# A change to a kernel

A Trainium2 kernel in Tile for eight cores. Each change is traced through the code before it is run; then its result is given, and at the end why.

## The inputs

From the reference program:

~~~python
kernel_name = 'mk_seq_postln_d1_jaxref_r4_25c299'
_drawn_inputs = setup_float32
def setup_float32(seed: int=0):
    np.random.seed(seed)
    _w = jnp.asarray
    def _L0_attn_setup():
        import jax, jax.numpy as jnp
        import numpy as np
        EPS = 1.1920929e-07
        NUM_HEADS = 16
        SOFTCAP = 50.0
        def rms_norm(x):
            return x * jax.lax.rsqrt(jnp.mean(x * x, axis=-1, keepdims=True) + EPS)
        key = jax.random.key(0)
        ks = jax.random.split(key, 5)
        B, S, D = (2, 512, 256)
        x = jax.random.normal(ks[0], (B, S, D), dtype=jnp.float32)
        w_q = jax.random.normal(ks[1], (D, D), dtype=jnp.float32) * 0.02
        w_k = jax.random.normal(ks[2], (D, D), dtype=jnp.float32) * 0.02
        w_v = jax.random.normal(ks[3], (D, D), dtype=jnp.float32) * 0.02
        w_o = jax.random.normal(ks[4], (D, D), dtype=jnp.float32) * 0.02
        return {'x': x, 'w_q': w_q, 'w_k': w_k, 'w_v': w_v, 'w_o': w_o}
    _L0_attn_in = _L0_attn_setup()
    def _L0_ffn_setup():
        import jax, jax.numpy as jnp
        import numpy as np
        EMB = 256
        FF = 4 * EMB
        def _ternary(w):
            scale = jnp.maximum(jnp.mean(jnp.abs(w)), 1e-08)
            w_t = jnp.clip(jnp.round(w / scale), -1.0, 1.0)
            return w + jax.lax.stop_gradient(w_t - w)
        key = jax.random.key(0)
        kx, k1, k2, kb1, kb2 = jax.random.split(key, 5)
        x = jax.random.normal(kx, (4, 512, EMB), dtype=jnp.float32)
        lim1 = 1.0 / np.sqrt(EMB)
        lim2 = 1.0 / np.sqrt(FF)
        W1 = jax.random.uniform(k1, (FF, EMB), jnp.float32, -lim1, lim1)
        b1 = jax.random.uniform(kb1, (FF,), jnp.float32, -lim1, lim1)
        W2 = jax.random.uniform(k2, (EMB, FF), jnp.float32, -lim2, lim2)
        b2 = jax.random.uniform(kb2, (EMB,), jnp.float32, -lim2, lim2)
        return {'x': x, 'W1': W1, 'b1': b1, 'W2': W2, 'b2': b2}
    _L0_ffn_in = _L0_ffn_setup()
    _d = {'L0_attn_x': _L0_attn_in['x'], 'L0_attn_w_q': _L0_attn_in['w_q'], 'L0_attn_w_k': _L0_attn_in['w_k'], 'L0_attn_w_v': _L0_attn_in['w_v'], 'L0_attn_w_o': _L0_attn_in['w_o'], 'L0_ffn_W1': _L0_ffn_in['W1'], 'L0_ffn_b1': _L0_ffn_in['b1'], 'L0_ffn_W2': _L0_ffn_in['W2'], 'L0_ffn_b2': _L0_ffn_in['b2']}
    _x0 = _d['L0_attn_x']
    _d['L0_attn_x'] = jax.random.normal(jax.random.fold_in(jax.random.key(0), 1), (4, 1024, 256), dtype=_x0.dtype)
    del _x0
    return _d
def setup_float32(seed=0):
    import zlib
    import numpy as np
    out = dict(_drawn_inputs(seed))
    spreads = {}
    factors = {'L0_attn_w_q': 5.643,
     'L0_attn_w_k': 5.554,
     'L0_attn_w_v': 4.208,
     'L0_attn_w_o': 4.227,
     'L0_ffn_b1': 23.418,
     'L0_ffn_b2': 64.0}
    for name, (base, spread) in spreads.items():
        noise = np.random.default_rng([zlib.crc32(name.encode()), seed]).standard_normal(out[name].shape)
        drawn = base * np.exp(spread * noise) if base else spread * noise
        out[name] = jnp.asarray(drawn.astype(out[name].dtype))
    for name, factor in factors.items():
        out[name] = (out[name] * factor).astype(out[name].dtype)
    return out
def setup_inputs():
    return {k: jnp.asarray(v).astype(jnp.bfloat16) for k, v in setup_float32(0).items()}
~~~

## The kernel

This version passes the check below. Parts that the changes do not touch are left out, as marked.

~~~python
import math
import numpy as np
import ml_dtypes
import concourse.bass as bass
import concourse.tile as tile
from concourse import mybir
from concourse.libnrt import logical_to_physical_core_id, PhysicalAddress
from concourse.replica_groups import get_dma_mask_from_physical
BF = mybir.dt.bfloat16
F32 = mybir.dt.float32
F16 = mybir.dt.float16
ALU = mybir.AluOpType
ACT = mybir.ActivationFunctionType
AX = mybir.AxisListType
S = 1024
D = 256
NQ = 512
EPS_RMS = 1.1920929e-07
EPS_LN = 1e-5
CAP = 50.0
SHIFT = 4.0
# ... lines 22 to 27 stand in the diff
    p = np.arange(128)
    b16 = (p[:, None] // 16 == p[None, :] // 16) / 16.0
    sel = np.zeros((4, 128, 128))
    for j in range(4):
        for i in range(16):
            for e in range(2):
                sel[e, 32 * j + i, 32 * j + 16 * e + i] = 1
                sel[2 + e, 32 * j + 16 + i, 32 * j + 16 * e + i] = 1
# ... lines 36 to 41 stand in the diff
    b = np.concatenate([b16, *seen, sel[0], sel[1], sel[2], sel[3]], axis=1)
    hide = np.concatenate([-4.0 * (np.arange(256)[None, :] > 2 * p[:, None] + r) for r in range(2)], axis=1)
    return b.astype(ml_dtypes.bfloat16), par.astype(np.float32), hide.astype(ml_dtypes.bfloat16)
def _plan(t):
    full = []
    for c in range(t):
        for j in range(4):
# ... lines 49 to 68 stand in the diff
    out = outs[0]
    pid = nc.partition_id()
    par_r = pid % 2
    cb, cp, hide = _consts()
    cb_d = nc.inline_tensor(cb, name="const_b")
# ... lines 74 to 76 left out
    with ExitStack() as ctx, tc.manual_schedule():
        cst = ctx.enter_context(tc.sbuf_pool(name="cst", bufs=1))
        big = ctx.enter_context(tc.sbuf_pool(name="big", bufs=1))
        wk = ctx.enter_context(tc.sbuf_pool(name="wk", bufs=2))
        ident_t = cst.tile([128, 128], BF, name="ident_t")
        warm = cst.tile([128, 512], BF, name="warm")
        eps_r = cst.tile([128, 1], F32, name="eps_r")
        shift = cst.tile([128, 1], F32, name="shift")
        mhalf = cst.tile([128, 1], F32, name="mhalf")
        junk = cst.tile([128, 1], F32, name="junk")
        nc.gpsimd.memset(eps_r[:], EPS_RMS)
        nc.vector.memset(warm[:], 0.0)
        nc.gpsimd.memset(ident_t[:], 1.0)
# ... lines 90 to 96 stand in the diff
        xb = big.tile([128, 8, D], BF, name="xb")
        xv = x[0].rearrange("(k p) d -> p k d", p=128)
        wq = big.tile([128, 2, D], BF, name="wq")
        wkk = big.tile([128, 2, D], BF, name="wkk")
        wv = big.tile([128, 2, D], BF, name="wv")
        wo = big.tile([128, 2, D], BF, name="wo")
        w1tn = big.tile([128, 2, 2048], BF, name="w1tn")
        w1 = w1tn[:, 0, :].rearrange("p (t d) -> p t d", t=8)
        w2 = big.tile([128, 2, FF], BF, name="w2")
        xq = big.tile([128, 4, D], BF, name="xq")
# ... lines 107 to 110 left out
        nc.sync.dma_start(out=c_b[:], in_=cb_d[:])
        nc.sync.dma_start(out=c_p[:], in_=cp_d[:])
        nc.sync.dma_start(out=wv[:], in_=ins["L0_attn_w_v"].rearrange("(t p) d -> p t d", p=128))
        nc.sync.dma_start(out=xq[:].unsqueeze(2), in_=x[0].rearrange("(t p two) d -> p t two d", p=128, two=2)[:, :, bass.ds(par_r, 1), :])
        nc.sync.dma_start(out=wo[:], in_=ins["L0_attn_w_o"].rearrange("(t p) d -> p t d", p=128))
        nc.sync.dma_start(out=w1, in_=ins["L0_ffn_W1"].rearrange("(t p) d -> p t d", p=128))
        nc.sync.dma_start(out=w2[:], in_=ins["L0_ffn_W2"].rearrange("(t p) f -> p t f", p=128))
        nc.sync.dma_start(out=c_h[:].unsqueeze(1), in_=hide_d[:].rearrange("p (two k) -> p two k", two=2)[:, bass.ds(par_r, 1), :])
        nc.scalar.activation(out=junk[:], in_=eps_r[:], func=ACT.Abs_reciprocal_sqrt)
        b1 = cst.tile([128, FF], BF, name="b1")
        b1c = cst.tile([8, 128], BF, name="b1c")
        b1T = cst.tile([128, 8], F32, name="b1T")
        b2 = cst.tile([128, D], BF, name="b2")
        ones_f = cst.tile([128, 128], F32, name="ones_f")
# ... lines 125 to 134 stand in the diff
        nc.sync.dma_start(out=b1[0:1, :], in_=ins["L0_ffn_b1"].rearrange("(o f) -> o f", o=1))
        nc.sync.dma_start(out=b1c[:], in_=ins["L0_ffn_b1"].rearrange("(t p) -> t p", p=128))
        nc.sync.dma_start(out=b2[:], in_=ins["L0_ffn_b2"].rearrange("(o f) -> o f", o=1).to_broadcast([128, D]))
        recv = [big.tile([128, 8, D], BF, name=f"recv{t}") for t in range(4)]
        cc = ctx.enter_context(tc.collective(
            replica_groups=[list(range(8))], shared_outs=[r[:] for r in recv], sems=4))
        xT = big.tile([128, 2, S], BF, name="xT")
        wqT = big.tile([128, 2, D], BF, name="wqT")
        wkT = big.tile([128, 2, D], BF, name="wkT")
        wvT = big.tile([128, 2, D], BF, name="wvT")
        woT = big.tile([128, 2, D], BF, name="woT")
        kT = big.tile([128, 2, S], BF, name="kT")
# ... lines 147 to 155 stand in the diff
                ps = bank(BF, 1024, tag, bufs)
                for t in range(2):
                    for kt in range(2):
                        nc.tensor.transpose(ps[:, kt * 256 + t * 128: kt * 256 + t * 128 + 128],
                                            w[:, t, kt * 128:(kt + 1) * 128], ident)
                nc.vector.tensor_copy(out=wT[:], in_=ps[:, 0:512].rearrange("p (k d) -> p k d", k=2))
            def transpose_x(half):
                for kt in range(2):
                    ps = bank(BF, 1024)
                    for bk in range(4):
                        nc.tensor.transpose(ps[:, bk * 128:(bk + 1) * 128], xb[:, half * 4 + bk, kt * 128:(kt + 1) * 128], ident)
                    nc.vector.tensor_copy(out=xT[:, kt, half * 512:(half + 1) * 512], in_=ps[:, 0:512])
            wps = bank(F32, 512)
# ... lines 169 to 172 left out
            xTq = xT[:].rearrange("p k (i two) -> p k i two", two=2)
            def project(u):
                kind, T, half = u["kind"], u["T"], u["half"]
                ps = u["ps"] = bank(F32, 512, u["tag"], u["bufs"])
                for kt in range(2):
                    if kind == "k":
                        nc.tensor.matmul(ps[:], wkT[:, kt, T * 128:(T + 1) * 128], xT[:, kt, half * 512:(half + 1) * 512],
                                         start=kt == 0, stop=kt == 1)
                if kind == "q":
                    for Tq in range(2):
                        for kt in range(2):
                            rhs = xTq[:, kt, half * 256:(half + 1) * 256, bass.ds(par_r, 1)].rearrange("p i o -> p (i o)")
                            nc.tensor.matmul(ps[:, 256 * Tq:256 * Tq + 256], wqT[:, kt, Tq * 128:(Tq + 1) * 128], rhs,
                                             start=kt == 0, stop=kt == 1)
                u["sq"] = prow.tile([128, 512], BF, name="sq")
                nc.scalar.activation(out=u["sq"][:], in_=ps[:], func=ACT.Square)
            def norm(u):
                kind, T, half, ps = u["kind"], u["T"], u["half"], u["ps"]
                ms = bank(F32, 512, u["tag"], u["bufs"])
                nc.tensor.matmul(ms[:], b16, u["sq"][:], start=True, stop=True)
                rs = prow.tile([128, 512], F32, name="rs")
                nc.scalar.activation(out=rs[:], in_=ms[:], func=ACT.Abs_reciprocal_sqrt, bias=eps_r[:])
# ... lines 195 to 204 stand in the diff
                                            in1=rs[:].rearrange("p (t i) -> p t i", t=2), op=ALU.mult)
                    for e in range(2):
                        nc.vector.tensor_scalar(out=qx[e][:, :, half * 256:(half + 1) * 256], in0=dst,
                                                scalar1=c_p[:, e:e + 1], scalar2=None, op0=ALU.mult)
            units = [dict(kind=k, T=T, half=h, tag="bank", bufs=6)
                     for k, T, h in (("k", 0, 0), ("k", 1, 0), ("q", 0, 0), ("q", 0, 1))]
            units[-1].update(tag="late", bufs=2)
# ... lines 212 to 215 left out
            norm(units[0])
            project(units[2])
            norm(units[1])
            project(units[3])
            norm(units[2])
# ... lines 221 to 227 stand in the diff
            for t in range(2):
                for kt in range(2):
                    nc.tensor.transpose(ps[:, kt * 256 + t * 128: kt * 256 + t * 128 + 128],
                                        wv[:, t, kt * 128:(kt + 1) * 128], ident)
            nc.vector.tensor_copy(out=wvT[:], in_=ps[:, 0:512].rearrange("p (k d) -> p k d", k=2))
        spare = big.tile([128, S], F32, name="spare")
        sq = big.tile([128, 2, S], mybir.dt.int16, name="sq")
        late = [dict(T=0, rs=sq[:, 1, :].bitcast(BF).rearrange("p (two c) -> p two c", two=2)),
                dict(T=1, rs=spare[:, 512:1024].bitcast(BF).rearrange("p (two c) -> p two c", two=2))]
        def late_project(u):
            ps = psum.tile([128, 512], F32, name="m", tag="m", bufs=2)
# ... lines 239 to 247 stand in the diff
            ms = psum.tile([128, 512], F32, name="m", tag="m", bufs=2)
            for i, u in enumerate(us):
                for b in range(4):
                    at = 32 * i + 8 * b
                    nc.tensor.matmul(ms[:, at:at + 8], u["sq"][:, 128 * b:128 * b + 128], b16.rearrange("p (h i) -> p h i", i=16)[:, :, 0],
                                     start=True, stop=True)
            half, y, t = [wk.tile([128, 32 * len(us)], F32, name=f"root{i}", bufs=1) for i in range(3)]
            I32 = mybir.dt.int32
            nc.vector.tensor_scalar(out=half[:], in0=ms[:, 0:32 * len(us)], scalar1=EPS_RMS, scalar2=None, op0=ALU.add)
            nc.vector.tensor_scalar(out=t[:].bitcast(I32), in0=half[:].bitcast(I32), scalar1=1, scalar2=None, op0=ALU.logical_shift_right)
            nc.vector.tensor_scalar(out=y[:].bitcast(I32), in0=t[:].bitcast(I32), scalar1=-1, scalar2=0x5F3759DF, op0=ALU.mult, op1=ALU.add)
            eng = nc.gpsimd
            eng.tensor_scalar(out=half[:], in0=half[:], scalar1=-0.5, scalar2=None, op0=ALU.mult)
            for _ in range(2):
                eng.tensor_tensor(out=t[:], in0=half[:], in1=y[:], op=ALU.mult)
                eng.tensor_tensor(out=t[:], in0=t[:], in1=y[:], op=ALU.mult)
                eng.tensor_scalar(out=t[:], in0=t[:], scalar1=1.5, scalar2=None, op0=ALU.add)
                eng.tensor_tensor(out=y[:], in0=t[:], in1=y[:], op=ALU.mult)
            parts = [wk.tile([128, 32 * len(us)], BF, name=f"part{i}", bufs=1) for i in range(2)]
            eng.tensor_copy(out=parts[0][:], in_=y[:])
            eng.tensor_tensor(out=parts[1][:], in0=y[:], in1=parts[0][:], op=ALU.subtract)
            for part in range(2):
                eng.tensor_copy(out=us[0]["rs"][:, part, :].rearrange("p (h i) -> p h i", i=16),
                                in_=parts[part][:].unsqueeze(2).to_broadcast([128, 32, 16]))
            push(urgent, 5, late_norm, us[0])
        def late_norm(u):
            T, raw = u["T"], u["raw"]
            rs = psum.tile([128, 512], F32, name="m", tag="m", bufs=2)
            for b in range(4):
                for part in range(2):
                    nc.tensor.matmul(rs[:, 128 * b:128 * b + 128], u["rs"][:, part, 128 * b:128 * b + 128], ident,
                                     start=part == 0, stop=part == 1)
# ... lines 280 to 289 stand in the diff
        w2T = big.tile([128, 8, D], BF, name="w2T")
        def values(kb2):
            ps = psum.tile([128, 512], F32, name="v", tag="m", bufs=2)
            for u in range(2):
                kb = kb2 * 2 + u
                for kt in range(2):
                    nc.tensor.matmul(ps[:, u * 256:(u + 1) * 256], xT[:, kt, kb * 128:(kb + 1) * 128],
# ... lines 297 to 302 stand in the diff
                    in_=vaug[0:64, 2 * kb2:2 * kb2 + 2].rearrange("p k (h e) i -> p k h e i", e=2)[:, :, :, e, :])
        def wo_weights():
            ps = psum.tile([128, 1024], BF, name="m", tag="m", bufs=2)
            for t in range(2):
                for kt in range(2):
                    nc.tensor.transpose(ps[:, kt * 256 + t * 128: kt * 256 + t * 128 + 128],
                                        wo[:, t, kt * 128:(kt + 1) * 128], ident)
            nc.tensor.transpose(ps[:, 512:520], b1c[:], ident[0:8, 0:8])
            nc.vector.tensor_copy(out=woT[:], in_=ps[:, 0:512].rearrange("p (k d) -> p k d", k=2))
            nc.vector.tensor_copy(out=b1T[:], in_=ps[:, 512:520])
        def ternary(w, tn, nm):
            flat = w.rearrange("p a b -> p (a b)")
            sums = cst.tile([128, 4], F32, name=f"sum{nm}")
            tot = cst.tile([128, 1], F32, name=f"tot{nm}")
            thr = cst.tile([128, 3], F32, name=f"thr{nm}")
            def absolute(pc):
                nc.vector.tensor_reduce(out=sums[:, pc:pc + 1], in_=flat[:, pc * 512:(pc + 1) * 512], axis=AX.X, op=ALU.add,
                                        apply_absolute_value=True)
            def total():
                nc.vector.tensor_reduce(out=tot[:], in_=sums[:], axis=AX.X, op=ALU.add)
            def threshold():
                pt = psum.tile([128, 512], F32, name="m", tag="m", bufs=2)
                nc.tensor.matmul(pt[:, 0:1], ones_f[:], tot[:], start=True, stop=True)
                nc.vector.tensor_scalar(out=thr[:, 0:1], in0=pt[:, 0:1], scalar1=1.0 / (FF * D), scalar2=1e-8, op0=ALU.mult, op1=ALU.max)
                nc.vector.tensor_scalar(out=thr[:, 1:2], in0=thr[:, 0:1], scalar1=0.5, scalar2=None, op0=ALU.mult)
                nc.vector.tensor_scalar(out=thr[:, 2:3], in0=thr[:, 0:1], scalar1=-0.5, scalar2=None, op0=ALU.mult)
            def cut(pc):
                sl = slice(pc * 512, (pc + 1) * 512)
                neg = wk.tile([128, 512], BF, name="neg")
# ... lines 332 to 341 left out
        def w2_transpose(t2, f4):
            t2v = t2.rearrange("p (t f) -> p t f", t=2)
            ps = psum.tile([128, 1024], BF, name="m", tag="m", bufs=2)
            for u in range(4):
                for ot in range(2):
# ... lines 347 to 353 stand in the diff
            c = Tile()
            c.t = t
            c.plan = _plan(t)
            c.acc = [None, None]
            c.evs = [None, None]
            c.left = 2 * [sum(len(bank) for _, g in c.plan for _, bank in g)]
            c.seen = set()
            c.yT = [big.tile([128, 2, 128], BF, name=f"yT{t}{T}") for T in range(2)]
            c.zT = wk.tile([128, 2, 128], BF, name="zT", bufs=4)
            c.h = wk.tile([128, 8, 128], F32, name="h", bufs=3) if t != ORDER[-1] else None
            c.hT = wk.tile([128, 8, 128], BF, name="hT", bufs=4)
# ... lines 365 to 368 left out
            pass
        def scores(g):
            sc = g.sc = psum.tile([128, 2, 512], F32, name="sc", tag="sc", bufs=2)
            for i in range(len(g.banks[0][1])):
# ... lines 373 to 383 stand in the diff
            n = g.cols * len(g.banks)
            g.at = st.size
            st.size += n
            nc.scalar.activation(out=st.th[:, g.at:g.at + n].rearrange("p (b w) -> p b w", w=g.cols),
# ... lines 388 to 405 stand in the diff
                if out and len(out[-1]) == 1 and out[-1][0].T == g.T and out[-1][0].c is g.c and out[-1][0].cols == g.cols \
                        and not {j for j, _ in out[-1][0].banks} & {j for j, _ in g.banks}:
                    out[-1].append(g)
                else:
                    out.append([g])
            return out
        def pv(groups):
            for pair in pairs(groups):
                c, T = pair[0].c, pair[0].T
                if c.acc[T] is None:
                    c.acc[T] = psum.tile([128, 2, 256], F32, name="acc", tag="acc", bufs=2)
                acc = c.acc[T]
                for i in range(len(pair[0].banks[0][1])):
                    for g, b, j, bank in [(g, b, j, bank) for g in pair for b, (j, bank) in enumerate(g.banks)]:
                        e, kb, col, q0, w, shared = bank[i]
                        h = 8 * T + 2 * j + e
# ... lines 422 to 430 stand in the diff
                    nc.vector.tensor_copy(out=ev[:], in_=acc[:, :, 0:128])
                    if c.t != ORDER[-1] or T == 0:
                        push(on_pe, 2, normalize, c, T)
        def normalize(c, T):
            ev = c.evs[T]
            yl = psum.tile([128, 2, 128], F32, name="m", tag="m", bufs=2)
            for k in (1, 0):
                for e in range(2):
                    nc.tensor.matmul(yl[:, k, :], selv[:, 2 * k + e, :], ev[:, e, :], start=e == 0, stop=e == 1)
            rl = wk.tile([128, 128], F32, name="rl")
            nc.vector.reciprocal(out=rl[:], in_=yl[:, 1, :])
            nc.vector.tensor_tensor(out=c.yT[T][:, 0, :], in0=yl[:, 0, :], in1=rl[:], op=ALU.mult)
            if T == 1:
                push(on_pe, 2, attn_out, c)
        unsafe = []
        drm = ctx.enter_context(tc.tile_pool(name="drm", bufs=1, space=bass.MemoryType.DRAM))
        flag = cst.tile([1, 1], mybir.dt.int32, name="flag")
        DECIDERS = [mybir.EngineType.PE, mybir.EngineType.Pool]
        def check(i):
            src = (qf[:].rearrange("p a b -> p (a b)"), kT[:, 0, :], kT[:, 1, :])[i]
            eng = nc.vector if i else nc.gpsimd
            eng.tensor_tensor(out=sq[:, min(i, 1), :].bitcast(BF), in0=src, in1=src, op=ALU.mult)
            if i:
                nc.vector.tensor_tensor(out=sq[:, 0, :], in0=sq[:, 0, :], in1=sq[:, 1, :], op=ALU.max)
            if i == 1:
                push(urgent, 1, check, 2)
            if i < 2:
                return
            n = S // 2
            while n:
                nc.gpsimd.tensor_tensor(out=sq[:, 0, 0:n], in0=sq[:, 0, 0:n], in1=sq[:, 0, n:2 * n], op=ALU.max)
                n //= 2
            most = cst.tile([1, 1], F32, name="most")
            nc.gpsimd.tensor_reduce(out=most[:], in_=sq[:, 0, 0:1].bitcast(BF), axis=AX.C, op=ALU.max)
            nc.gpsimd.tensor_scalar(out=flag[:], in0=most[:], scalar1=LIMIT, scalar2=None, op0=ALU.is_gt)
            push(on_pe, 5, decide)
        def decide():
            unsafe.append(nc.values_load(flag[0:1, 0:1], engines=DECIDERS, min_val=0, max_val=1))
            unsafe.append(slots[0])
# ... lines 470 to 472 left out
        def exact():
# ... lines 474 to 478 left out
            num = big.tile([128, 2], F32, name="num")
            kv = xb[:].rearrange("p a b -> p (a b)")
            prod = w1tn[:].rearrange("p a b -> p (a b)").bitcast(F32)
            qb = big.tile([128, 16], BF, name="qb")
            u = spare
            w = big.tile([128, 256], F32, name="we")
            y = big.tile([128, 16], F32, name="y16")
            ye = big.tile([128, D], BF, name="ye")
            yt = big.tile([128, 128], BF, name="yt")
            pool.memset(num[:, 0:1], math.e)
            pool.memset(num[:, 1:2], -1.0)
            pool.dma_start(out=qd[:].rearrange("(T p) i -> p T i", p=128), in_=qf[:])
            pool.dma_start(out=kd[:].rearrange("(T p) i -> p T i", p=128), in_=kT[:])
            for kb in range(8):
                pool.dma_start(out=vd[:, kb * 128:(kb + 1) * 128, :].rearrange("h p d -> p h d"), in_=vaug[:, kb, :, 0:16])
# ... lines 494 to 497 left out
            def add(a, b):
                pool.tensor_tensor(out=a, in0=a, in1=b, op=ALU.add)
            def larger(a, b):
                pool.tensor_tensor(out=a, in0=a, in1=b, op=ALU.subtract)
                pool.tensor_scalar(out=a, in0=a, scalar1=0.0, scalar2=None, op0=ALU.max)
                add(a, b)
            def power(buf):
                pool.tensor_tensor(out=buf, in0=num[:, 0:1].to_broadcast([128, 128]), in1=buf, op=ALU.pow)
            for c in tiles:
                for h in range(16):
                    pool.dma_start(out=qb[:], in_=qd[16 * h:16 * h + 16, 128 * c.t:128 * c.t + 128].rearrange("d i -> i d"))
                    blocks = [u[:, 128 * b:128 * b + 128] for b in range(2 * c.t + 2)]
                    for b, ub in enumerate(blocks):
                        kb = kv.rearrange("p (d k) -> p d k", d=16)
                        pd = prod.rearrange("p (d k) -> p d k", d=16)
                        pool.dma_start(out=kb, in_=kd[16 * h:16 * h + 16, 128 * b:128 * b + 128].unsqueeze(0).to_broadcast([128, 16, 128]))
                        pool.tensor_tensor(out=pd, in0=kb, in1=qb[:].unsqueeze(2).to_broadcast([128, 16, 128]), op=ALU.mult)
                        fold(pd, 16, add)
                        pool.tensor_scalar(out=ub, in0=pd[:, 0], scalar1=2.0 / (4.0 * CAP), scalar2=None, op0=ALU.mult)
                        power(ub)
                        pool.tensor_scalar(out=ub, in0=ub, scalar1=1.0, scalar2=None, op0=ALU.add)
                        pool.tensor_tensor(out=ub, in0=ub, in1=num[:, 1:2].to_broadcast([128, 128]), op=ALU.pow)
                        pool.tensor_scalar(out=ub, in0=ub, scalar1=-2.0, scalar2=1.0, op0=ALU.mult, op1=ALU.add)
                    pool.tensor_tensor(out=u[:, 256 * c.t:256 * c.t + 256], in0=u[:, 256 * c.t:256 * c.t + 256], in1=c_h[:], op=ALU.add)
# ... lines 522 to 526 left out
                    for b, ub in enumerate(blocks):
                        pool.tensor_scalar(out=ub, in0=ub, scalar1=w[:, 0:1], scalar2=CAP, op0=ALU.subtract, op1=ALU.mult)
                        power(ub)
                        if b:
                            pool.tensor_tensor(out=den, in0=den, in1=ub, op=ALU.add)
# ... lines 532 to 535 left out
                        pool.dma_start(out=vb, in_=vd[h, 128 * b:128 * b + 128, :].unsqueeze(0).to_broadcast([128, 128, 16]))
                        pool.tensor_tensor(out=pd, in0=vb, in1=ub.unsqueeze(2).to_broadcast([128, 128, 16]), op=ALU.mult)
                        fold(pd, 128, add)
                        if b:
                            pool.tensor_tensor(out=y[:], in0=y[:], in1=pd[:, 0], op=ALU.add)
                        else:
                            pool.tensor_copy(out=y[:], in_=pd[:, 0])
                    fold(den, 128, add)
                    pool.tensor_tensor(out=w[:, 128:129], in0=w[:, 128:129], in1=num[:, 1:2], op=ALU.pow)
                    pool.tensor_scalar(out=ye[:, 16 * h:16 * h + 16], in0=y[:], scalar1=w[:, 128:129], scalar2=None, op0=ALU.mult)
# ... lines 546 to 550 left out
        def moments(src):
            st = wk.tile([128, 6], F32, name="st", bufs=4)
            nc.vector.bn_stats(out=st[:], in_=src)
            return st
        def spread(st):
            mv = wk.tile([128, 2], F32, name="mv", bufs=4)
            ve = wk.tile([128, 1], F32, name="ve", bufs=4)
            rstd = wk.tile([128, 1], F32, name="rstd", bufs=4)
            nc.vector.bn_aggr(out=mv[:], in_=st[:])
            nc.vector.tensor_scalar(out=ve[:], in0=mv[:, 1:2], scalar1=EPS_LN, scalar2=None, op0=ALU.add)
            nc.gpsimd.tensor_tensor(out=rstd[:], in0=ve[:], in1=mhalf[:], op=ALU.pow)
            return mv, rstd
        def project_out(c, halves):
            if 0 in halves:
                c.wops = psum.tile([128, 512], F32, name="m", tag="m", bufs=2)
            for J in halves:
                nc.tensor.matmul(c.wops[:, 0:256], c.yT[J][:, bass.ds(unsafe[0], 1), :].rearrange("p o q -> p (o q)"), woT[:, J, :],
                                 start=J == 0, stop=J == 1)
        def attn_out(c):
# ... lines 570 to 573 left out
            c.st = moments(c.r[:])
            if c is not cz:
                c.st = spread(c.st)
                push(on_dve, 1, normed_rows, c)
        def normed_rows(c):
            mv, rstd = c.st
            c.zb = wk.tile([128, 256], BF, name="zb", bufs=3)
            nc.vector.tensor_scalar(out=c.zb[:], in0=c.r[:], scalar1=mv[:, 0:1], scalar2=rstd[:], op0=ALU.subtract, op1=ALU.mult)
            c.z = wk.tile([128, 256], F32, name="z", bufs=4)
            if c is not cz:
                nc.gpsimd.tensor_scalar(out=c.z[:], in0=c.r[:], scalar1=mv[:, 0:1], scalar2=rstd[:], op0=ALU.subtract, op1=ALU.mult)
            push(on_pe, 1, turned_rows, c)
        def turned_rows(c):
# ... lines 587 to 590 left out
            if c is not cz:
                nc.gpsimd.tensor_tensor(out=c.z[:], in0=c.z[:], in1=b2[:], op=ALU.add)
                push(on_pe, 1, hidden, c, 0)
                push(on_pe, 2, hidden, c, 4)
# ... lines 595 to 603 left out
        def hidden(c, f):
            hp = psum.tile([128, 4, 128], F32, name="m", tag="m", bufs=2)
            up(hp, c, f)
            nc.vector.tensor_tensor(out=c.h[:, f:f + 4, :], in0=hp[:], in1=b1T[:, f:f + 4].unsqueeze(2).to_broadcast([128, 4, 128]),
                                    op=ALU.add)
# ... lines 609 to 611 left out
        def residual(fp, c):
            c.r2 = wk.tile([128, 256], F32, name="r2", bufs=4)
            nc.vector.tensor_tensor(out=c.r2[:], in0=fp, in1=c.z[:], op=ALU.add)
        def result(c):
            mv, rstd = c.scale
            c.ob = big.tile([128, D], BF, name=f"ob{c.t}")
            nc.vector.tensor_scalar(out=c.ob[:], in0=c.r2[:], scalar1=mv[:, 0:1], scalar2=rstd[:], op0=ALU.subtract, op1=ALU.mult)
        def ship(cs):
            for arm in tc.SwitchCoreId([mybir.EngineType.Pool, mybir.EngineType.SP], n=256):
# ... lines 621 to 628 left out
                if rank == 0:
                    if ca in cs:
                        cc.wait_entry_barrier(synchronizes=[r[:] for r in recv])
                    for c in cs:
                        nc.gpsimd.tensor_copy(out=recv[c.t][:, 0, :], in_=c.ob[:])
                        cc.wait_inc(cc.sems[c.t], 56, acquire=[recv[c.t][:]])
                        ov = out[:, 256 * c.t:256 * (c.t + 1), :].rearrange("b (p two) d -> p b (two d)", two=2)
                        rv = recv[c.t][:].rearrange("p (b two) d -> p b (two d)", two=2)
                        nc.sync.dma_start(out=ov, in_=rv)
        slots = [0]
        on_pe, on_dve, urgent = [], [], []
        def push(queue, delay, f, *a):
            queue.append((slots[0] + delay, f, a))
        def slot(last=False):
            slots[0] += 1
            for queue in (urgent, on_dve, on_pe) + ((on_pe,) if slots[0] >= 26 and last else ()):
                for i, (ready, f, a) in enumerate(queue):
                    if ready <= slots[0] and (f is not hidden or weights_done) and (f is not attn_out or unsafe and slots[0] > unsafe[1] + 2) \
                            and (f is not decide or weights_done):
# ... lines 648 to 650 left out
        weights_done = []
        def weight_chain(w, tn, nm, transposes, then):
            absolute, total, threshold, cut = ternary(w, tn, nm)
            def sums(pc):
                absolute(pc)
                if pc < 3:
                    push(on_dve, 1, sums, pc + 1)
                else:
                    total()
                    push(on_pe, 5 if nm == "1" else 1, limit)
            def limit():
                threshold()
                push(on_dve, 1, cuts, 0)
            def cuts(pc):
                cut(pc)
                if pc < 3:
                    push(on_dve, 1, cuts, pc + 1)
                else:
                    push(on_pe, 1, turn, 0)
            def turn(k):
                transposes(tn, k)
                if k == 0:
                    push(on_pe, 1, turn, 1)
                else:
                    then()
            push(on_dve, 3, sums, 0)
        push(on_pe, 1, turn_wv)
        for kb2 in range(4):
            push(on_pe, (3, 5, 12, 22)[kb2], values, kb2)
        for i, u in enumerate(late):
# ... lines 681 to 689 stand in the diff
            for T in range(2):
                for cols, banks in c.plan:
                    g = Group()
                    g.c, g.T, g.cols, g.banks = c, T, cols, banks
                    groups.append(g)
        steps = []
        for i, g in enumerate(groups):
            n = g.cols * len(g.banks)
            if i in (0, 2, len(groups) - 2) or steps[-1].cols + n > 3072:
                st = Step()
                st.groups, st.cols, st.size, st.th = [], 0, 0, None
# ... lines 701 to 706 stand in the diff
            n = len(st.groups)
            before = pairs(before)
            for i, g in enumerate(st.groups):
                tanh(g, st)
                if todo:
# ... lines 712 to 715 left out
        scores(groups[0])
        scores(groups[1])
        for g in steps[0].groups:
            tanh(g, steps[0])
            scores(todo.pop(0))
        ca, cb, cd, cz = tiles
        for k, st in enumerate(steps):
            before = steps[k - 1].groups if k else []
            if k + 1 < len(steps):
                advance(steps[k + 1], before)
            else:
                while on_pe or on_dve or urgent:
                    slot()
                hp = [psum.tile([128, 2, 128], F32, name=f"hp{f}", tag=tag, bufs=2) for f, tag in ((0, "sc"), (1, "acc"))]
                fpa = psum.tile([128, 256], F32, name="fpa", tag="sc", bufs=2)
# ... lines 731 to 736 left out
            exps(st)
        pv(steps[-1].groups)
# ... lines 739 to 742 left out
        hp.append(psum.tile([128, 4, 128], F32, name="hp2", tag="acc", bufs=2))
# ... lines 744 to 750 left out
        cz.st = spread(cz.st)
# ... lines 752 to 755 left out
        fpd = psum.tile([128, 256], F32, name="fpd", tag="sc", bufs=2)
        down(fpd[:], cd, 0)
        normed_rows(cz)
        mv, rstd = cz.st
        off = wk.tile([128, 1], F32, name="off")
        nc.vector.scalar_tensor_tensor(out=off[:], in0=mv[:, 0:1], scalar=-1.0, in1=rstd[:], op0=ALU.mult, op1=ALU.mult)
# ... lines 762 to 767 left out
        st = moments(cb.r2[:])
        residual(fpd[:], cd)
        cb.scale = spread(st)
# ... lines 771 to 777 left out
        hp.append(psum.tile([128, 2, 128], F32, name="hp3", tag="m", bufs=2))
# ... lines 779 to 789 left out
~~~

## The check

Each version is built for the chip and then run in the instruction-level simulator with its race detector on. The run must end, and the outputs must be finite and agree with the reference within bounds. A version can fail by a data race, a semaphore race, a deadlock, NaN or inf, wrong values, a read of memory that it has not written, or a refusal by the build. The simulator fills memory that was never written with NaN and refuses most reads of bytes that still belong to an earlier tile. Tile gives a tile its slot at its first write; tiles of one tag take their slots in the order in which the code first writes them, while other ready work may be reordered; a deadlock over slots is found when the kernel is built. The race detector takes semaphore waits and drains, with what follows from them, as order. Queue order serves between TensorE's matmuls and transposes, except in the row-tile case below; on another engine it does not order a compute instruction's write after an earlier compute instruction's read, whatever the distance. It also counts as data races, when nothing orders them, two engines on one PSUM bank and 32-partition quadrant, reads included; two matmuls from different row tiles of one tiling mode into one bank and quadrant; and two Pool instructions in which different Q7 cores both read or both write the same 16 partitions, the cores being counted from each operand's start partition. A wait on an engine's compute instruction covers its earlier compute instructions. Most reads of SBUF or PSUM bytes last written under another tensor's name are refused, padding included.

## Change 1, to the kernel above

~~~diff
--- before.py
+++ after.py
@@ -22,6 +22,7 @@
 LIMIT = 18.0
 FF = 1024
 ORDER = (0, 1, 2, 3)
+FINE = (1, 2, 3)
 def input_shard_spec():
     return {"L0_attn_x": (("core_a", "core_b"), None, None)}
 def _consts():
@@ -36,6 +37,13 @@
     i = np.arange(32)
     seen = [np.concatenate([2 * i[None, :] + r >= (p % 64)[:, None]] + 2 * [64 + 2 * i[None, :] + r >= p[:, None]], axis=1)
             for r in range(2)]
+    h = i[:16]
+    key = np.where(p < 96, p, p - 96)
+    for r in range(2):
+        second = 2 * (h[None, :] + 16) + r >= (p % 64)[:, None]
+        third = 2 * (h[None, :] + np.where(p < 96, 32, 0)[:, None]) + r >= key[:, None]
+        fourth = 2 * (h[None, :] + 48) + r >= p[:, None]
+        seen[r] = np.concatenate([seen[r], second, third, third, fourth, fourth], axis=1)
     par = np.zeros((128, 2))
     par[:, 0] = (p // 16) % 2 == 0
     par[:, 1] = (p // 16) % 2 == 1
@@ -49,20 +57,32 @@
             bank = []
             for i in range(4):
                 e, kb = divmod(4 * c + i, 2 * t)
-                bank.append((e, kb, 128 * i, 0, 128, False))
+                bank.append((e, kb, 128 * i, 0, 128, ""))
             full.append((j, bank))
     diag = []
     for j in range(4):
-        bank = [(e, 2 * t, 64 * e, 64, 64, False) for e in range(2)]
+        bank = [(e, 2 * t, 64 * e, 64, 64, "") for e in range(2)]
         for u in range(2):
-            at, q = 128 + 96 * u, 64 * u
-            for e in range(2):
-                bank.append((e, 2 * t + u, at, q, 32, True))
-            for e in range(2):
-                bank.append((e, 2 * t + u, at + 32 + 32 * e, q + 32, 32, False))
+            kb, q = 2 * t + u, 64 * u
+            if t not in FINE:
+                at = 128 + 96 * u
+                for e in range(2):
+                    bank.append((e, kb, at, q, 32, "both"))
+                for e in range(2):
+                    bank.append((e, kb, at + 32 + 32 * e, q + 32, 32, ""))
+            else:
+                at = 128 + 80 * u
+                for e in range(2):
+                    bank.append((e, kb, at, q + 16, 16, "both"))
+                for e in range(2):
+                    bank.append((e, kb, at + 16 + 16 * e, q + 32, 16, "long"))
+                    bank.append((1 - e, kb, at + 16 + 16 * e, q, 16, "short"))
+                for e in range(2):
+                    bank.append((e, kb, at + 48 + 16 * e, q + 48, 16, ""))
         diag.append((j, bank))
     groups = [(512, full[i:i + 2]) for i in range(0, len(full), 2)]
-    return groups + [(320, diag[0:2]), (320, diag[2:4])]
+    cols = 288 if t in FINE else 320
+    return groups + [(cols, diag[0:2]), (cols, diag[2:4])]
 def kernel(tc, ins, outs):
     nc = tc.nc
     x = ins["L0_attn_x"]
@@ -90,7 +110,7 @@
         nc.gpsimd.affine_select(out=ident_t[:], in_=ident_t[:], pattern=[[-1, 128]], compare_op=ALU.is_equal,
                                 fill=0.0, base=0, channel_multiplier=1)
         ident = ident_t[:]
-        c_b = cst.tile([128, 832], BF, name="c_b")
+        c_b = cst.tile([128, 992], BF, name="c_b")
         c_p = cst.tile([128, 2], F32, name="c_p")
         c_h = cst.tile([128, 256], BF, name="c_h")
         b16 = c_b[:, 0:128]
@@ -125,10 +145,10 @@
         ones_r = cst.tile([128, 256], BF, name="ones_r")
         vaug = big.tile([128, 8, 16, 32], BF, name="vaug")
         vlow = big.tile([128, 8, 16, 32], BF, name="vlow")
+        vshort = big.tile([128, 6, 8, 32], BF, name="vshort")
         nc.gpsimd.memset(shift[:], -SHIFT)
         nc.gpsimd.memset(mhalf[:], -0.5)
         nc.gpsimd.memset(vaug[:, :, :, 16:32], 1.0)
-        nc.gpsimd.memset(vlow[:], 0.0)
         nc.vector.memset(ones_f[:], 1.0)
         nc.vector.memset(ones_r[:], 1.0)
         nc.vector.memset(b1[:], 0.0)
@@ -147,9 +167,18 @@
         qf = big.tile([128, 2, NQ], BF, name="qf")
         qx = [big.tile([128, 2, NQ], BF, name=f"qx{e}") for e in range(2)]
         kz = big.tile([128, 2, 8, 128], BF, name="kz")
-        msk = cst.tile([128, 96], BF, name="msk")
-        low = cst.tile([128, 96], F16, name="low")
-        with tc.psum_pool(name="pro", bufs=1) as pro, tc.sbuf_pool(name="prow", bufs=3) as prow:
+        strip = big.tile([128, 2, 6, 224], BF, name="strip")
+        qm = [big.tile([128, 2, 8, 16], BF, name=f"qm{e}") for e in range(2)]
+        def key_strip(eng, T, b, n, w):
+            src = kT[:, T, 128 * b:128 * (b + n)].rearrange("p (k c) -> p k c", c=128)
+            dst = kz[:, T, b:b + n] if w == 64 else strip[:, T, b - 2:b - 2 + n]
+            for e, at, n_keys in ((0, 0, w), (1, w, w), (0, 2 * w, 32)):
+                if at < dst.shape[2]:
+                    eng.tensor_scalar(out=dst[:, :, at:at + n_keys], in0=src[:, :, 0:n_keys],
+                                      scalar1=c_p[:, e:e + 1], scalar2=None, op0=ALU.mult)
+        msk = cst.tile([128, 176], BF, name="msk")
+        low = cst.tile([128, 176], F16, name="low")
+        with tc.psum_pool(name="pro", bufs=1) as pro, tc.sbuf_pool(name="prow", bufs=2) as prow:
             def bank(dt, cols, tag="bank", bufs=6):
                 return pro.tile([128, cols], dt, name=tag, tag=tag, bufs=bufs)
             def transpose_w(w, wT, tag="bank", bufs=6):
@@ -195,10 +224,8 @@
                 if kind == "k":
                     dst = kT[:, T, half * 512:(half + 1) * 512]
                     nc.vector.tensor_tensor(out=dst, in0=ps[:], in1=rs[:], op=ALU.mult)
-                    low = dst.rearrange("p (k c) -> p k c", c=128)[:, :, 0:64]
-                    for e in range(2):
-                        nc.vector.tensor_scalar(out=kz[:, T, 4 * half:4 * half + 4, 64 * e:64 * e + 64], in0=low,
-                                          scalar1=c_p[:, e:e + 1], scalar2=None, op0=ALU.mult)
+                    key_strip(nc.vector, T, 4 * half, 4, 64)
+                    key_strip(nc.gpsimd, T, 2, 2, 96)
                 else:
                     dst = qf[:, :, half * 256:(half + 1) * 256]
                     nc.vector.tensor_tensor(out=dst, in0=ps[:].rearrange("p (t i) -> p t i", t=2),
@@ -221,7 +248,7 @@
             norm(units[3])
             nc.vector.tensor_copy(
                 out=msk[:].unsqueeze(1),
-                in_=c_b[:, 128:320].rearrange("p (two i) -> p two i", two=2)[:, bass.ds(par_r, 1), :])
+                in_=c_b[:, 128:480].rearrange("p (two i) -> p two i", two=2)[:, bass.ds(par_r, 1), :])
         psum = ctx.enter_context(tc.psum_pool(name="ps", bufs=1, reuse_waits="tile"))
         def turn_wv():
             ps = psum.tile([128, 1024], BF, name="m", tag="m", bufs=2)
@@ -239,9 +266,9 @@
             for kt in range(2):
                 nc.tensor.matmul(ps[:], wkT[:, kt, u["T"] * 128:u["T"] * 128 + 128], xT[:, kt, 512:1024],
                                  start=kt == 0, stop=kt == 1)
-            raw = u["raw"] = wk.tile([128, 512], F32, name="raw", bufs=2) if u["T"] == 0 else spare[:, 0:512]
+            raw = u["raw"] = wk.tile([128, 512], F32, name="raw", bufs=1) if u["T"] == 0 else spare[:, 0:512]
             nc.vector.tensor_copy(out=raw[:], in_=ps[:])
-            u["sq"] = wk.tile([128, 512], BF, name="lsq", bufs=3)
+            u["sq"] = wk.tile([128, 512], BF, name="lsq", bufs=2)
             nc.gpsimd.tensor_tensor(out=u["sq"][:], in0=raw[:], in1=raw[:], op=ALU.mult)
             push(urgent, 2 if u is late[0] else 3, late_roots, [u])
         def late_roots(us):
@@ -280,10 +307,8 @@
             dst = kT[:, T, 512:1024]
             nc.vector.tensor_tensor(out=dst, in0=raw[:], in1=rs[:], op=ALU.mult)
             eng = nc.gpsimd if T else nc.vector
-            low = dst.rearrange("p (k c) -> p k c", c=128)[:, :, 0:64]
-            for e in range(2):
-                eng.tensor_scalar(out=kz[:, T, 4:8, 64 * e:64 * e + 64], in0=low,
-                                        scalar1=c_p[:, e:e + 1], scalar2=None, op0=ALU.mult)
+            key_strip(eng, T, 4, 4, 64)
+            key_strip(eng, T, 4, 4, 96)
             if T:
                 push(urgent, 1, check, 1)
         w1T = big.tile([128, 2, FF], BF, name="w1T")
@@ -297,10 +322,12 @@
                                      wvT[:, kt, :], start=kt == 0, stop=kt == 1)
             nc.vector.tensor_copy(out=vaug[:, kb2 * 2:kb2 * 2 + 2, :, 0:16],
                                   in_=ps[:].rearrange("p (u h i) -> p u h i", u=2, h=16))
-            for e in range(2):
-                nc.gpsimd.tensor_copy(
-                    out=vlow[64 * e:64 * e + 64, 2 * kb2:2 * kb2 + 2].rearrange("p k (h e) i -> p k h e i", e=2)[:, :, :, e, :],
-                    in_=vaug[0:64, 2 * kb2:2 * kb2 + 2].rearrange("p k (h e) i -> p k h e i", e=2)[:, :, :, e, :])
+            heads = vaug[:, 2 * kb2:2 * kb2 + 2].rearrange("p k (h e) i -> p k h e i", e=2)
+            moved = vlow[:, 2 * kb2:2 * kb2 + 2].rearrange("p k (h e) i -> p k h e i", e=2)
+            nc.gpsimd.tensor_copy(out=moved[64:128, :, :, 1, :], in_=heads[0:64, :, :, 1, :])
+            if kb2 in FINE:
+                nc.gpsimd.tensor_copy(out=moved[96:128, :, :, 0, :], in_=heads[0:32, :, :, 0, :])
+                nc.gpsimd.tensor_copy(out=vshort[96:128, 2 * kb2 - 2:2 * kb2], in_=heads[0:32, :, :, 1, :])
         def wo_weights():
             ps = psum.tile([128, 1024], BF, name="m", tag="m", bufs=2)
             for t in range(2):
@@ -347,7 +374,7 @@
                     nc.tensor.transpose(ps[:, u * 256 + ot * 128:u * 256 + ot * 128 + 128],
                                         t2v[:, ot, (f4 * 4 + u) * 128:(f4 * 4 + u + 1) * 128], ident)
             nc.vector.tensor_copy(out=w2T[:, f4 * 4:(f4 + 1) * 4, :], in_=ps[:].rearrange("p (u d) -> p u d", u=4))
-        selv = c_b[:, 320:832].rearrange("p (s m) -> p s m", s=4)
+        selv = c_b[:, 480:992].rearrange("p (s m) -> p s m", s=4)
         class Tile:
             pass
         def make_tile(t):
@@ -373,11 +400,18 @@
                 for b, (j, bank) in enumerate(g.banks):
                     e, kb, col, q0, w, shared = bank[i]
                     q0 += 128 * g.c.t
-                    if shared and e:
+                    if shared == "both" and e or shared == "short":
                         continue
-                    keys = kz[32 * j:32 * j + 32, g.T, kb, :] if shared else kT[32 * j:32 * j + 32, g.T, kb * 128:(kb + 1) * 128]
-                    rhs = qf if shared else qx[e]
-                    nc.tensor.matmul(sc[:, b, col:col + w], keys, rhs[32 * j:32 * j + 32, g.T, q0:q0 + w], start=True, stop=True)
+                    rows = slice(32 * j, 32 * j + 32)
+                    keys, rhs = kT[rows, g.T, kb * 128:(kb + 1) * 128], qx[e][rows, g.T, q0:q0 + w]
+                    if shared == "both":
+                        keys = kz[rows, g.T, kb, :]
+                        rhs = qf[rows, g.T, q0:q0 + w]
+                    elif shared == "long":
+                        keys, rhs = strip[rows, g.T, kb - 2, 96 * e:96 * e + 128], qm[e][rows, g.T, kb, :]
+                    nc.tensor.matmul(sc[:, b, col:col + w], keys, rhs, start=True, stop=True)
+        def edge(m, g):
+            return (m[:, 0:96] if g.cols == 320 else m[:, 96:176]).unsqueeze(1).unsqueeze(1)
         def tanh(g, st):
             if st.th is None:
                 st.th = wk.tile([128, 3072], F16, name="th", bufs=3)
@@ -388,18 +422,18 @@
                                  in_=g.sc[:, 0:len(g.banks), 0:g.cols], func=ACT.Tanh, scale=1.0 / (4.0 * CAP))
             if st is steps[-1]:
                 v = st.th[:, g.at:g.at + n].rearrange("p (b w) -> p b w", w=g.cols)
-                v = v[:, :, 128:320].rearrange("p b (u w) -> p b u w", u=2)
+                v = v[:, :, 128:g.cols].rearrange("p b (u w) -> p b u w", u=2)
                 nc.vector.tensor_tensor(out=v, in0=v, op=ALU.add,
-                                        in1=low[:].unsqueeze(1).unsqueeze(1).to_broadcast([128, len(g.banks), 2, 96]))
+                                        in1=edge(low, g).to_broadcast([128, len(g.banks), 2, v.shape[3]]))
         def exps(st):
             st.pt = wk.tile([128, 3072], BF, name="pt", bufs=3)
             nc.scalar.activation(out=st.pt[:, 0:st.size], in_=st.th[:, 0:st.size], func=ACT.Exp, scale=CAP, bias=shift[:])
             for g in st.groups:
                 g.p = st.pt[:, g.at:g.at + g.cols * len(g.banks)].rearrange("p (b w) -> p b w", w=g.cols)
-                if g.cols == 320 and st is not steps[-1]:
-                    v = g.p[:, :, 128:320].rearrange("p b (u w) -> p b u w", u=2)
+                if g.cols < 512 and st is not steps[-1]:
+                    v = g.p[:, :, 128:g.cols].rearrange("p b (u w) -> p b u w", u=2)
                     nc.vector.tensor_tensor(out=v, in0=v, op=ALU.mult,
-                                            in1=msk[:].unsqueeze(1).unsqueeze(1).to_broadcast([128, len(g.banks), 2, 96]))
+                                            in1=edge(msk, g).to_broadcast([128, len(g.banks), 2, v.shape[3]]))
         def pairs(groups):
             out = []
             for g in groups:
@@ -422,9 +456,15 @@
                         c.left[T] -= 1
                         first = (T, j) not in c.seen
                         c.seen.add((T, j))
-                        val = vlow if shared else vaug
-                        nc.tensor.matmul(acc[32 * j:32 * j + 32, e, q0:q0 + w], val[:, kb, h, :],
-                                         g.p[:, b, col:col + w], start=first, stop=c.left[T] < 4,
+                        val, keys = vaug[:, kb, h, :], slice(0, 128)
+                        if shared == "both":
+                            val, keys = (vlow if e else vaug)[:, kb, h, :], slice(64 * e, 64 * e + 64)
+                        elif shared == "long":
+                            keys = slice(0, 96)
+                        elif shared == "short":
+                            val, keys = vshort[:, kb - 2, h // 2, :] if e else vlow[:, kb, h, :], slice(96, 128)
+                        nc.tensor.matmul(acc[32 * j:32 * j + 32, e, q0:q0 + w], val[keys, :],
+                                         g.p[keys, b, col:col + w], start=first, stop=c.left[T] < 4,
                                          skip_group_check=True)
                 if c.left[T] == 0:
                     ev = c.evs[T] = wk.tile([128, 2, 128], BF, name="ev", bufs=3)
@@ -681,9 +721,9 @@
             push(urgent, 3 + 3 * i, late_project, u)
         push(urgent, 9, check, 0)
         push(on_pe, 18, wo_weights)
-        tn2 = big.tile([128, 2048], BF, name="tn2")
+        tn2 = xT[:].rearrange("p a b -> p (a b)")
         weight_chain(w1, w1tn[:, 1, :], "1", w1_transpose, lambda: (
-            weights_done.append(1), weight_chain(w2[:], tn2[:], "2", w2_transpose, lambda: None)))
+            weights_done.append(1), weight_chain(w2[:], tn2, "2", w2_transpose, lambda: None)))
         tiles = [make_tile(t) for t in ORDER]
         groups = []
         for c in tiles:
@@ -701,6 +741,9 @@
                 steps.append(st)
             steps[-1].groups.append(g)
             steps[-1].cols += n
+        for e in range(2):
+            nc.gpsimd.tensor_tensor(out=qm[e][:], in0=qx[e][:].rearrange("p t (b i) -> p t b i", i=64)[:, :, :, 32:48],
+                                    in1=qx[1 - e][:].rearrange("p t (b i) -> p t b i", i=64)[:, :, :, 0:16], op=ALU.add)
         nc.gpsimd.tensor_scalar(out=low[:], in0=msk[:], scalar1=4.0, scalar2=-4.0, op0=ALU.mult, op1=ALU.add)
         todo = list(groups[2:])
         def advance(st, before):
~~~

### Trace

1. The diff in order.
   - FINE = (1, 2, 3) is added. `seen[r]` grows from 96 to 176 columns, so c_b goes to 128+352+512 = 992.
   - `_plan` gives entries the tags "", "both", "long" and "short"; FINE diagonal banks have 288 columns.
   - vshort is added, the vlow memset goes, and strip, qm and `key_strip` are added. msk and low are widened, and prow goes to bufs 2.
   - `norm` and `late_norm` call `key_strip`. The msk copy source and `selv` offset move.
   - `raw` goes to bufs 1 and `lsq` to 2. `values` writes vlow[64:128], vlow[96:128] and vshort[96:128].
   - `scores` selects keys by tag, `tanh` and `exps` select masks by `g.cols`.
   - `pv` slices the contraction rows: 0:64, 64:128, 0:96 or 96:128, writing acc (psum tag "acc").
   - tn2 becomes a view of xT. qm is formed on Pool before the scores.

2. Constants. `seen[r]` was 32+2·32 = 96 columns and gains five blocks of 16, giving 176. Then 128+2·176 = 480 is where `selv` starts, and 480+512 = 992 matches c_b. A FINE u-block is 16 both, 16+16 long/short and 16+16 for the rest, 80 in all; 128+2·80 = 288. `edge` yields m[:, 96:176], which is 80 columns, and v has (288-128)/2 = 80. These agree.

3. `key_strip`. For w = 64 the destination is 128 wide, so `at` = 0 and 64 run and `at` = 128 is skipped. For w = 96 the width is 224, and 0:96, 96:192 and 192:224 are filled. Early units call b=2, n=2, filling strip blocks 0 and 1; late units call b=4, n=4, filling blocks 2 to 5. Scores read `kb - 2` with kb from 2 to 7, so 0 to 5. The slice 96e:96e+128 is 0:128 or 96:224, both written. In SBUF, kT is produced by Vector and read by Pool or Vector under Tile's dependencies. This closes.

4. qm. A block is 64 queries and there are 512/64 = 8 blocks, indexed by kb = 2t+u, and q0 = 128t+64u = 64·kb agrees. The long entry for head e uses queries 32:48, and the short entry for 1-e uses queries 0:16 in the same 16 columns. qm[e] adds exactly these two sets, with qx[e] and qx[1-e] occupying separate rows through c_p. In the strip for e, columns 96:128 hold the first 32 keys of the other head. The intended scores result.

5. Is vlow still read where it was never written, now that its memset is gone? "both" with e=1 reads `vlow[64:128]` at odd h, written by `moved[64:128, :, :, 1, :]`. "short" with e=0 reads `vlow[96:128]` at even h, written for kb2 in FINE, that is kb 2 to 7, which are the only FINE blocks. "short" with e=1 reads vshort[96:128] at kb-2 from 0 to 5, written as 2·kb2-2:2·kb2, and h // 2 matches 8 odd heads. "both" with e=0 reads vaug rows 0:64, and the copies carry i up to 32, so the ones come along. No unwritten byte is reached.

6. Does xT as tn2 overwrite x before its last reader? `values` 3 becomes ready at slot 22 and sits early in on_pe. Chain 1 runs sums from slot 3 to 6, limit about 11, cuts 12 to 15, turns 16 and 17. Chain 2 sums begin about 20, reach 23, limit 24 and first cut 25 at the earliest. The late projections are at slots 3 and 6. The last x read is therefore issued before the first cut, and delays push the cut later too; the slot bookkeeping that is left out could shift it, but Tile orders the write after the issued reads. No fault is shown.

7. pv, non-FINE tile t=0, first diagonal pair. The loop is over i outermost and over the (g, b, j) banks inside. i=2 has e=0, "both", giving `keys = slice(0, 64)`; i=3 has e=1, "both", giving `slice(64, 128)`. The matmul is
   `acc[32 * j:32 * j + 32, e, q0:q0 + w]` with `val[keys, :]` and `g.p[keys, b, col:col + w]`.
   With a pair covering j = 0 to 3, PE issues four matmuls of 64 rows at partition 0, then four of 64 rows at partition 64.

8. Where do they land? acc is [128, 2, 256] F32: 2·256·4 = 2048 bytes per partition, one whole bank. e=0 covers bytes 0 to 1023 and e=1 bytes 1024 to 2047 of the same bank. For j=0 both write partitions 0 to 31, the same quadrant. The contraction is 64 rows and the output 32 partitions in both, so the tiling mode is one, with row position 0 against row position 64.

9. Does anything order the pair? Between i=2 at j=0 and i=3 at j=0 stand only three further matmuls, to the other quadrants. They share g.p, produced before both, so neither waits on a result of the other; no read of acc comes until `c.left[T] == 0`. The Trainium skill's PSUM page says different row tiles may not access one PSUM bank at the same time and that software must synchronise them; it measured PSUM_COLLISION, or silently wrong sums, for two row tiles into one bank and quadrant. Tile gives two TensorE instructions queue order only, which does not hold across row tiles. Before the change every pv matmul contracted all 128 rows (vlow was zero in the other half), so there was one row tile. The disjoint columns do not help, since bank and quadrant decide. Followed to a failure.

10. FINE tiles repeat it: "both" again uses 0:64 and 64:128. "short" adds a 32-row tile at 96, but its neighbours of "long" contract 96 rows from 0, so that is another mode. In `scores` the 32-row tiles differ by j, yet each j has its own bank b within a group, and reuse of an sc slot passes through the ACT read. No second case is needed.

11. Pool copies in `values`: the copy to 64:128 has Q7 core 2 (counted from the operand start) at partitions 96 to 111, while the copy to 96:128 has core 0 there. The bytes differ (odd against even heads). Both also read heads from partition 0, with the same cores. This is a weaker, possible second race; its class would be the same.

12. Weighing. Shapes, writes and xT reuse close. The pairs of 64-row matmuls into one acc bank and quadrant occur on every schedule, from the first diagonal pair on, with no wait between them. The forecast is a data race in PSUM.

Verdict before the run: it fails with a data race (chance of passing: 6 in 100).

### Result

The version failed with a data race.

~~~text
concourse.bass_interp.WorkerRaceCondition: Worker process crashed during simulation: 1 (exit code 1), 2 (exit code 1), 3 (exit code 1), 4 (exit code 1), 5 (exit code 1), 6 (exit code 1), 7 (exit code 1), 8 (exit code 1)
Worker 1 raised bass_rust.PsumBankConflict: PSUM bank conflict (core 0): PE WRITE(acc_557) and the earlier PE WRITE(acc_557) both use PSUM bank 6, partitions 0-31, and nothing orders them: the earlier instruction is PE instruction #432 and engine PE is only synchronized with PE instructions through #366. PSUM collision: two Tensor Engine matmuls from different row tiles (stationary operands at SBUF partitions 0 and 64, tiling mode 64x32) write the same PSUM bank quadrant (partitions 0-31 and 0-31) without ordering. The PE array runs different row tiles of one tiling mode concurrently; on trn2  [cut]
Prior Instruction I-566 :  PE Matmult wait:S[DVE_88]>=28 out=[dt.float32@acc_557_set:[[512, 32], [1, 32]]] in=[dt.bfloat16@pt_469_set+128:[[3072, 64], [1, 32]], dt.bfloat16@vaug_152_set:[[4096, 64], [1, 32]]] start_tensor_calc=False stop_tensor_calc=False tile_size=(64, 32) tile_position=(0, 0) ldweights=False  layer=timed_kernel
Current Instruction I-570 :  PE Matmult out=[dt.float32@acc_557_set+256:[[512, 32], [1, 32]]] in=[dt.bfloat16@pt_469_set+196736:[[3072, 64], [1, 32]], dt.bfloat16@vlow_153_set+262176:[[4096, 64], [1, 32]]] start_tensor_calc=False stop_tensor_calc=False tile_size=(64, 32) tile_position=(64, 0) ldweights=False  layer=timed_kernel
Prior Instruction Traceback:
File "kernel.py", line 768, in kernel
advance(steps[k + 1], before)
File "kernel.py", line 757, in advance
pv(pair)
File "kernel.py", line 466, in pv
nc.tensor.matmul(acc[32 * j:32 * j + 32, e, q0:q0 + w], val[keys, :],
~~~

## Trying a fix

Steps 7 to 9 found this fault. The message pairs I-566, 64 rows at partition 0, with I-570, vlow rows at partition 64, both 64x32, in acc_557, bank 6, partitions 0-31. One repair is to leave the "both" products one row position per tiling mode; zeroed vlow[0:64] permits that.

~~~diff
--- before.py
+++ after.py
@@ -150,4 +150,5 @@
         nc.gpsimd.memset(mhalf[:], -0.5)
         nc.gpsimd.memset(vaug[:, :, :, 16:32], 1.0)
+        nc.gpsimd.memset(vlow[0:64], 0.0)
         nc.vector.memset(ones_f[:], 1.0)
         nc.vector.memset(ones_r[:], 1.0)
@@ -459,5 +460,5 @@
                         val, keys = vaug[:, kb, h, :], slice(0, 128)
                         if shared == "both":
-                            val, keys = (vlow if e else vaug)[:, kb, h, :], slice(64 * e, 64 * e + 64)
+                            val, keys = (vlow if e else vaug)[:, kb, h, :], slice(0, 128 if e else 64)
                         elif shared == "long":
                             keys = slice(0, 96)
~~~

The odd head now contracts 128 rows, with zeros against the even head's keys, so 64x32 occurs only at row 0 and 32x32 only at row 96. The odd values in rows 64:128 are all written, so no NaN enters. The memset uses Pool cores 0 to 3 on their own partitions. Left over are the overlapping Pool copies of step 11 and the untested FINE products of 96 and 32 rows; either could surface now. Chance of passing: 77 in 100.

The patched version was refused by the build.

~~~text
(TensorTensor: I-1187)Source Kernel "test_kernel:timed_kernel"File "kernel.py",line 502 [ERROR] [NCC_EBIR039] Integer operation max with dtype int16 not supported on Pool engine - This operation/dtype combination is not supported on Pool engine. Bitwise ops (and, or, xor, not) are only supported on DVE for 32-bit integers. abs_value_int is a unary op and not valid for TensorTensor.
~~~

### A second try, on top of the first

The run reports no race, but a refusal by the build does not show whether the simulation would pass, so the first cause is neither refuted nor confirmed by it. The new message names TensorTensor I-1187, a max on int16 on the Pool engine, at line 502. Counting the printed lines through the diff and the added memset, line 502 is the `nc.gpsimd.tensor_tensor` max inside `while n:` of `check`, on `sq`, which is allocated as int16. Neither change 1 nor the first patch wrote that line, so nothing printed explains why it is refused only now. The repair can keep the integer comparison of the bf16 bits on an engine that takes it. Vector already does the same int16 max a few lines above; no other printed Pool instruction takes an int16 max.

~~~diff
--- before.py
+++ after.py
@@ -500,5 +500,5 @@
             n = S // 2
             while n:
-                nc.gpsimd.tensor_tensor(out=sq[:, 0, 0:n], in0=sq[:, 0, 0:n], in1=sq[:, 0, n:2 * n], op=ALU.max)
+                nc.vector.tensor_tensor(out=sq[:, 0, 0:n], in0=sq[:, 0, 0:n], in1=sq[:, 0, n:2 * n], op=ALU.max)
                 n //= 2
             most = cst.tile([1, 1], F32, name="most")
~~~

The ten halving steps compute the same maxima on Vector, where every int16 value is exact in fp32. Tile orders each step after the last and orders the Pool reduction after them. No tile and no byte is added. The risks are a further refusal that stood behind this one, and the Pool copies into vlow rows 96 to 127 or the FINE products, if the simulation had not yet covered them. Chance of passing: 77 in 100.

The patched version passed the check.

The run confirms both patches together, neither alone, and the patched version was not run on a chip. The patch cures the fault: among the `acc` products 64x32 is left only at row 0 and 32x32 only at row 96. It gives up the trimming for the odd "both" heads, adds a memset, and moves the halving maxima of `check` from Pool to Vector. Why the build refused that int16 max only now stays open.

## Why change 1 failed

The deciding rule stands in the message and the Trainium skill's PSUM page: different row tiles of one tiling mode may not write one bank and quadrant unordered. What protected these lines before the change was `val = vlow if shared else vaug`, with both heads' "shared" products contracting all 128 rows and zeros opposite the other head's keys. A run on a chip could be harmed: the page measured the collision error at four or more fp32 columns per matmul, and these have 32.

The second refusal is one of engine and dtype by its message: the build refused the int16 max on Pool, although the kernel above passed the check with that line in it, and took the same maximum on Vector.

The trace in hindsight. The forecast was right. Steps 7 to 9 decided it, and they hold.

Step 6 rested on the left-out body of `slot`; the patched version keeps xT as `tn2`, and it passed. Step 11's doubt was not borne out: the Pool copies into `vlow[64:128]` and `vlow[96:128]` stand unchanged in the patched version, and no race was reported there. Step 10's "long" and "short" products, of 96 and 32 rows, also stand unchanged and passed; its repeat of the "both" fault in the FINE tiles went with the same edited line.

The trace did not look at the int16 max on Pool in `check`, a line that change 1 leaves alone; the build's refusal showed only once the first patch was in.

To carry over. When a change trims a matmul's contraction to the rows that hold data, compare the operands' start partitions with the output's PSUM bank and quadrant: two 64-row matmuls of one tiling mode from rows 0 and 64 into one bank and quadrant need an order that the TensorE queue does not give, while zero-padded 128-row operands did not.
